# A change to a kernel

A Trainium2 kernel in raw Bass. Each change is traced through the code before it is run; then its result is given, and at the end why.

## The inputs

The reference program's inputs, by name, type and shape:

~~~text
x: float32 [2, 512, 128]
ctx_1024: float32 [2, 77, 128]
L0_xattn_in_proj_w: float32 [384, 128]
L0_xattn_in_proj_b: float32 [384]
L0_xattn_out_w: float32 [128, 128]
L0_xattn_out_b: float32 [128]
L0_xattn_score_w: float32 [1, 128]
L0_xattn_score_b: float32 [1]
L1_xattn_WQ1: float32 [128, 128]
L1_xattn_WK1: float32 [128, 128]
L1_xattn_WV1: float32 [128, 128]
L1_xattn_WQ2: float32 [128, 128]
L1_xattn_WK2: float32 [128, 128]
L1_xattn_WV2: float32 [128, 128]
L1_xattn_W_ff1: float32 [128, 512]
L1_xattn_b_ff1: float32 [512]
L1_xattn_W_ff2: float32 [512, 128]
L1_xattn_b_ff2: float32 [128]
L1_xattn_g1: float32 [128]
L1_xattn_be1: float32 [128]
L1_xattn_g2: float32 [128]
L1_xattn_be2: float32 [128]
L1_xattn_g3: float32 [128]
L1_xattn_be3: float32 [128]
L2_xattn_ln1_g: float32 [128]
L2_xattn_ln1_b: float32 [128]
L2_xattn_sa_wq: float32 [128, 128]
L2_xattn_sa_bq: float32 [128]
L2_xattn_sa_wk: float32 [128, 128]
L2_xattn_sa_bk: float32 [128]
L2_xattn_sa_wv: float32 [128, 128]
L2_xattn_sa_bv: float32 [128]
L2_xattn_sa_wo: float32 [128, 128]
L2_xattn_sa_bo: float32 [128]
L2_xattn_ln2_g: float32 [128]
L2_xattn_ln2_b: float32 [128]
L2_xattn_ca_wq: float32 [128, 128]
L2_xattn_ca_bq: float32 [128]
L2_xattn_ca_wk: float32 [128, 128]
L2_xattn_ca_bk: float32 [128]
L2_xattn_ca_wv: float32 [128, 128]
L2_xattn_ca_bv: float32 [128]
L2_xattn_ca_wo: float32 [128, 128]
L2_xattn_ca_bo: float32 [128]
L2_xattn_ln3_g: float32 [128]
L2_xattn_ln3_b: float32 [128]
L2_xattn_fc1_w: float32 [128, 512]
L2_xattn_fc1_b: float32 [512]
L2_xattn_fc2_w: float32 [512, 128]
L2_xattn_fc2_b: float32 [128]
L3_xattn_ln1_g: float32 [128]
L3_xattn_ln1_b: float32 [128]
L3_xattn_ln2_g: float32 [128]
L3_xattn_ln2_b: float32 [128]
L3_xattn_ln3_g: float32 [128]
L3_xattn_ln3_b: float32 [128]
L3_xattn_a1_wq: float32 [128, 128]
L3_xattn_a1_wk: float32 [128, 128]
L3_xattn_a1_wv: float32 [128, 128]
L3_xattn_a1_wo: float32 [128, 128]
L3_xattn_a1_bo: float32 [128]
L3_xattn_a2_wq: float32 [128, 128]
L3_xattn_a2_wk: float32 [128, 128]
L3_xattn_a2_wv: float32 [128, 128]
L3_xattn_a2_wo: float32 [128, 128]
L3_xattn_a2_bo: float32 [128]
L3_xattn_ff_w1: float32 [128, 1024]
L3_xattn_ff_b1: float32 [1024]
L3_xattn_ff_w2: float32 [512, 128]
L3_xattn_ff_b2: float32 [128]
L3_xattn_d_q1: float32 [1]
L3_xattn_d_k1: float32 [1]
L3_xattn_d_v1: float32 [1]
L3_xattn_d_w1: float32 [1]
L3_xattn_d_q2: float32 [1]
L3_xattn_d_k2: float32 [1]
L3_xattn_d_v2: float32 [1]
L3_xattn_d_w2: float32 [1]
~~~

## The kernel

This version passes the check below. Parts that the changes do not touch are left out, as marked.

~~~python
from contextlib import ExitStack
import numpy as np
import concourse.bass as bass
from concourse import mybir
F32 = mybir.dt.float32
BF16 = mybir.dt.bfloat16
F16 = mybir.dt.float16
I16 = mybir.dt.int16
ALU = mybir.AluOpType
ACT = mybir.ActivationFunctionType
AX = mybir.AxisListType.X
P = 128
D = 128
B, N, M = 2, 512, 77
H = 16
DH = D // H
QB = N // P
T = B * QB
NT = B * N
U = B * H
TOPK = 10
FF = 512
FC = FF // P
# ... lines 24 to 30 left out
ONE_SCALE = float(np.float32(1.0) / np.sqrt(np.float32(D)))
# ... lines 32 to 43 left out
SPREAD = ["L1_xattn_g1", "L1_xattn_be1", "L1_xattn_g2", "L1_xattn_be2", "L1_xattn_g3", "L1_xattn_be3",
          "L2_xattn_sa_bv", "L1_xattn_b_ff2", "L2_xattn_sa_bo", "L2_xattn_ca_bo", "L2_xattn_fc2_b",
          "L3_xattn_a1_bo", "L3_xattn_a2_bo", "L3_xattn_ff_b2"]
BIAS = {"L1.ff": "L1_xattn_b_ff2", "L2.ca0": "L2_xattn_sa_bo", "L2.co": "L2_xattn_ca_bo", "L2.ff": "L2_xattn_fc2_b",
# ... lines 48 to 50 left out
DQ1, DK1, DV1, DW1, DQ2, DK2, DV2, DW2, SCORE_B = range(9)
SQUARE = ["L1_xattn_WK2", "L1_xattn_WV2", "L2_xattn_ca_wk", "L2_xattn_ca_wv", "L3_xattn_a2_wk", "L3_xattn_a2_wv",
# ... lines 53 to 55 left out
          "L3_xattn_a1_wq", "L3_xattn_a1_wk", "L3_xattn_a1_wv", "L3_xattn_a1_wo",
          "L3_xattn_a2_wq", "L3_xattn_a2_wo"]
SQUARE_LOAD = 6
BANDS = 4
V = H // BANDS
BAND = P // BANDS
VW = DH + 1
def spare_row(v):
    return BAND - 1 - DH * v
# ... lines 65 to 70 stand in the diff
FLAT_BLOCKS = -(-FLAT // P)
FLAT_ROUND_BEHIND, FLAT_KEYS_BEHIND, FLAT_VALUES_BEHIND = 2, 3, 4
STOP = 3
def flat_pieces():
    for h in range(H):
        m = 0
        while m < M:
            block, p = divmod(h * M + m, P)
            n = min(M - m, P - p)
            yield h, m, n, block, p
            m += n
# ... lines 82 to 86 left out
def build(nc, ins, out, stop=99):
    ctx = ExitStack()
    with ctx:
        def sb(name, shape, dt=F32):
            return ctx.enter_context(nc.sbuf_tensor(name, shape, dt))
        sems = {}
        families = {
            "one": (["L1.sa", "L1.ca"], dict(s=T, exp=T, t=T, pt=T, o=T, m=T, x=T)),
            "heads": (["L2.sa", "L2.ca"], dict(sc=4 * T, max=4 * T, maxT=B * V, qs=B * V, s=8 * T, e=8 * T,
                                               pv=4 * T, o=B * V, ot=B * V, out=B * V)),
# ... lines 97 to 111 left out
        def S(name):
            name = shared.get(name, (name, 0))[0]
            if name not in sems:
                sems[name] = ctx.enter_context(nc.semaphore(name.replace(".", "_")))
            return sems[name]
# ... lines 117 to 128 left out
        W = {n: wsq[:, i, :] for i, n in enumerate(SQUARE)}
# ... lines 130 to 133 left out
        ident, ident16 = sb("ident", [P, P]), sb("ident16", [P, P], BF16)
# ... lines 135 to 144 left out
        no_weight = sb("no_weight", [P, BAND], BF16)
        e_buf = sb("e_buf", [P, 2, 2048])
        t_buf = sb("t_buf", [P, 2, 2048], BF16)
        pt_buf = sb("pt_buf", [P, 2, 512])
# ... lines 149 to 155 stand in the diff
        gel = sb("gel", [P, 2, N])
        st = sb("st", [P, T, 6])
        mv = sb("mv", [P, T, 2])
        rstd = sb("rstd", [P, T])
# ... lines 160 to 167 left out
        q_stack = sb("q_stack", [P, U * N], BF16)
        k_stack = sb("k_stack", [P, U * N], BF16)
        sders = sb("sders", [P, 16])
# ... lines 171 to 185 left out
        l0_pt = e_buf[0:M, 1, 1024:1024 + B * H * TOPK]
        l0_od = e_buf[:, 1, 1536:1536 + B * H * TOPK].rearrange("p (b h q) -> p b h q", b=B, h=H)
        l0_ot = sb("l0_ot", [P, B, TOPK])
        l0_ao = sb("l0_ao", [TOPK, B, D])
        q_int, k_int = q_stack[:, 0:NT], q_stack[:, NT:2 * NT]
        k_band = q_stack[:, 2 * NT:6 * NT].rearrange("p (v n) -> p v n", v=V)
        v_band = q_stack[:, 6 * NT:10 * NT].rearrange("p (t b h c) -> p t b h c", b=B, h=H, c=BAND)
# ... lines 193 to 201 stand in the diff
        q_shift = k_stack[:, 0:8 * NT].bitcast(F32).rearrange("p (b v n) -> p b v n", b=B, v=V)
        neg_max = k_stack[:, 8 * NT:16 * NT].bitcast(F32)
        v_one = sb("v_one", [P, QB, B, H, VW])
        e_ring = [e_buf[:, i // 2, i % 2 * NT:(i % 2 + 1) * NT].rearrange("p (j n) -> p j n", j=2) for i in range(4)]
        e_ring += [t_buf[:, i, :].bitcast(F32).rearrange("p (j n) -> p j n", j=2) for i in range(2)]
        o_sb = v_rows[:, :, :].rearrange("p (k t) d -> p k (t d)", k=2)
        ps = ctx.enter_context(nc.psum_tensor("ps", [P, 8, 512], F32))
        ps_flat = ps[:, :, :].rearrange("p b c -> p (b c)")
        def tile(a, i):
            return a[:, i * P:(i + 1) * P]
        def col(name, k=0):
            return cols[:, COL[name] + k:COL[name] + k + 1]
# ... lines 214 to 217 left out
        def half(a, i):
            return a[:, i * N:(i + 1) * N]
# ... lines 220 to 231 left out
        def ln_turn(name, k):
            if name in ("L1.ln3", "L2.ln1"):
                return B * ln_index["L1.ln3"] + 2 * k + (1 if name == "L1.ln3" else 2)
            return B * ln_index[name] + k + 1
# ... lines 236 to 245 stand in the diff
            return pair, g // V, g % V, qb
        final, final_each = {0: ("L0.x", QB), 1: ("L1.ln3.x", 1), 2: ("L2.ff.x", 1)}.get(stop, ("L3.ff.x", 1))
        block = ctx.enter_context(nc.Block())
        @block.sync
        def _(sp):
# ... lines 251 to 271 left out
            sp.wait_ge(S("L3.vflat.base"), 1)
            sp.wait_ge(S("ctx.quant"), 2)
            for h, m, n, block, p in flat_pieces():
                sp.dma_start(v_flat[p:p + n, :, block, h * DH:(h + 1) * DH], vc3[m:m + n, :, h * DH:(h + 1) * DH]
                             ).then_inc(S("L3.vflat"), 16)
            if stop >= 3:
                for n in range(PAIRS):
                    done, value = turned(n)
                    sp.wait_ge(S("ints.rounded"), 2 * (n + 1))
                    if n >= TURNING:
                        sp.wait_ge(S("ints.pt"), n - TURNING + 1)
# ... lines 283 to 296 left out
        def _(pool):
# ... lines 298 to 341 left out
            def rstds_of(name, k):
                r = rstd[:, k * QB:(k + 1) * QB]
                pool.wait_ge(S("ln.mv"), ln_turn(name, k))
                pool.tensor_scalar(r, mv[:, k * QB:(k + 1) * QB, 1], EPS, None, ALU.add).then_inc(S("ln.ve"), 1)
                pool.wait_ge(S("ln.ve"), ln_turn(name, k))
                pool.tensor_tensor(r, r, minus_half[:, :], ALU.pow).then_inc(S("ln.rstd"), 1)
# ... lines 348 to 352 left out
            def add_bias(name, free, k, halves):
                pool.wait_ge(S(free), count(*free.rsplit(".", 1)) + halves)
                bias = spread[:, SPREAD.index(BIAS[name]), :].unsqueeze(1).broadcast_to([P, QB, D])
                pool.tensor_tensor(half_rows(x, k), half_rows(x, k), bias, ALU.add).then_inc(S("add.biased"), 1)
# ... lines 357 to 372 left out
            if stop >= 1:
# ... lines 374 to 378 left out
                for h in range(B):
                    pool.wait_ge(S("L1.ln2.x"), count("L1.ln2", "x") + h + 1)
                    bias = spread[:, SPREAD.index(BIAS["L1.ff"]), :].unsqueeze(1).broadcast_to([P, QB, D])
# ... lines 382 to 410 left out
            def shift_pairs():
                def shift(n):
                    c = 2 * (n % 8)
                    pool.wait_ge(S("ints.nm"), n + 1)
                    pool.tensor_scalar(stats[:, 1, c:c + 2], stats[:, 0, c:c + 2], sders[:, 8:9], None, ALU.mult
                                       ).then_inc(S("ints.m"), 1)
                def rounded(n):
                    pool.wait_ge(S("ints.recip"), n // 2 + 1)
                    if n >= TURNING:
                        pool.wait_ge(*turned(n - TURNING))
                    for j in range(2):
                        c = 2 * (n % 8) + j
                        pool.tensor_scalar(t_rows[n % TURNING][:, j, :], e_ring[n % len(e_ring)][:, j, :],
                                          stats[:, 2, c:c + 1], 0.0, ALU.mult, ALU.add).then_inc(S("ints.rounded"), 1)
                for n in range(PAIRS + ROUND_BEHIND):
                    if n < PAIRS:
# ... lines 427 to 434 stand in the diff
                                       ).then_inc(S("cross.scaled"), 1)
            for layer in ("L2", "L3"):
                for k in range(3):
                    if stop >= int(layer[1]):
                        name, added = f"{layer}.ln{k + 1}", f"{layer}.{('ca0', 'co', 'ff')[k]}"
                        if name == "L3.ln1":
# ... lines 441 to 447 stand in the diff
                                add_bias(added, f"{name}.xh", h, B)
                        if layer == "L2" and k == 0:
                            diagonals()
                        if layer == "L2" and k == 1 and stop >= 3:
                            pool.wait_ge(S("heads.pv"), count("L2.sa", "pv") + 4 * T)
                            pool.memset(v_band[:, :, :, :, :], 0.0).then_inc(S("L3.v.base"), 1)
                    if layer == "L3" and k == 0 and stop >= 3:
                        shift_pairs()
                    if layer == "L3" and k == 1 and stop >= 3:
# ... lines 457 to 466 stand in the diff
                    turn_half(src, ready, k, each)
            def project(name, w, k, bank):
                return pe.matmul(ps[:, bank, :], w, half(xT, k), start=True, stop=True)
            def qkv(name, wq, wk, wv, k):
                pe.wait_ge(S("state.T"), state(name, k))
                project(name, wq, k, 2 + k).then_inc(S(f"{name}.q.mm"), 1)
                project(name, wk, k, 4 + k).then_inc(S(f"{name}.k.mm"), 1)
# ... lines 474 to 477 left out
            def single_attention(name, q_ready, q_count, keys, width, values, causal, between={}):
                def scores(i):
                    if i >= 2:
                        pe.wait_ge(S("one.exp"), count(name, "exp") + i - 1)
                    n = width(i)
                    mm = pe.matmul(ps[:, 2 + i % 2, 0:n], tile(qT, i), keys(i), start=True, stop=not causal)
                    if causal:
                        mm = pe.matmul(ps[:, 2 + i % 2, n - P:n], ident16[:, :], hide_q[:, :], start=False, stop=True)
                    mm.then_inc(S("one.s"), 1)
                def turn(i):
                    pe.wait_ge(S("one.exp"), count(name, "exp") + i + 1)
# ... lines 489 to 495 left out
                def outputs(i):
                    pe.wait_ge(S("one.pt"), count(name, "pt") + i + 1)
                    if i >= 2:
                        pe.wait_ge(S("one.x"), count(name, "x") + i - 1)
                    n = width(i)
                    for c in range(0, n, P):
                        w = min(P, n - c)
                        mm = pe.matmul(ps[:, 6 + i % 2, 0:P], pt_buf[0:w, i % 2, c:c + P], values(i, c // P),
                                       start=(c == 0), stop=(c + P >= n))
                    mm.then_inc(S("one.o"), 1)
# ... lines 506 to 515 left out
            def out_rows(name, w2, k):
                pe.wait_ge(S("ff.hid"), count(name, "hid") + FC * (k + 1))
# ... lines 518 to 522 left out
            def feed_forward(name, w1, w2):
                pe.wait_ge(S("ffw.loaded"), 96)
                for n in range(B * FC):
                    k, c = divmod(n, FC)
                    if c == 0:
                        pe.wait_ge(S("state.T"), state(name, k))
                    if n >= 4:
                        pe.wait_ge(S("ff.hid"), count(name, "hid") + n - 3)
                    pe.matmul(ps[:, HIDDEN[n % 4], :], tile(w1, c), half(xT, k), start=True, stop=True
                              ).then_inc(S("ff.h"), 1)
                    if c == 0 and k >= 1:
                        out_rows(name, w2, k - 1)
                out_rows(name, w2, B - 1)
            def gated_feed_forward(name, w1, w2):
# ... lines 537 to 542 stand in the diff
                        pe.wait_ge(S("ff.hid"), count(name, "hid") + n - 1)
                    pe.matmul(ps[:, HIDDEN[2 * (n % 2)], :], tile(w1, c), half(xT, k), start=True, stop=True)
                    pe.matmul(ps[:, HIDDEN[2 * (n % 2) + 1], :], tile(w1, FC + c), half(xT, k), start=True, stop=True
                              ).then_inc(S("ff.h"), 1)
                for k in range(B):
                    out_rows(name, w2, k)
# ... lines 549 to 561 stand in the diff
                for j in range(BANDS):
                    r = slice(BAND * j, BAND * (j + 1))
                    mm = pe.matmul(ps[:, 4 * (i % 2) + j, 0:n], qT[r, at:at + P], keys(r), start=True, stop=not causal)
                if causal:
# ... lines 566 to 577 left out
            def head_outputs(name, blocks, rows, keys, values, ready, each):
                def scores(m):
                    g, kb = divmod(m, blocks)
                    b, v = divmod(g, V)
                    for pair in range(2):
                        n = 2 * m + pair
                        slot = n % 3
                        pe.wait_ge(S("heads.qs"), count(name, "qs") + max(g + 1, 2 * slot + 2))
                        if n >= 3:
                            pe.wait_ge(S("heads.e"), count(name, "e") + n - 2)
                        for j in (2 * pair, 2 * pair + 1):
                            r = slice(BAND * j, BAND * (j + 1))
                            mm = pe.matmul(ps[0:rows, 2 * slot + j % 2, 0:N - kb * P], keys(b, v, r, kb),
                                           q_shift[r, b, v, kb * P:N], start=True, stop=True)
                        mm.then_inc(S("heads.s"), 1)
                def outputs(m):
                    g, kb = divmod(m, blocks)
                    b, v = divmod(g, V)
                    pe.wait_ge(S(ready), count(*ready.rsplit(".", 1)) + each * (m + 1))
                    if m == 0:
                        pe.wait_ge(S("heads.qs"), count(name, "qs") + B * V)
                    if kb == 0 and g >= 1:
                        pe.wait_ge(S("heads.o"), count(name, "o") + g)
                    for j in range(BANDS):
                        e = e_ring[(2 * m + j // 2) % len(e_ring)]
                        mm = pe.matmul(ps[BAND * j:BAND * j + VW, 6, kb * P:N], values(b, v, j, kb),
                                       e[0:rows, j % 2, 0:N - kb * P], start=(kb == 0), stop=(kb == blocks - 1))
                    mm.then_inc(S("heads.pv"), 1)
# ... lines 606 to 622 left out
            def cross():
                def scores(i):
                    if i >= 2:
                        pe.wait_ge(S("cross.sub"), i - 1)
                    for g, (h0, n) in enumerate(CROSS_GROUPS):
                        mm = pe.matmul(ps[:, 3 * (i % 2) + g, 0:n * M], tile(q_int, i), km3[:, i // QB, h0:h0 + n, :],
                                       start=True, stop=True)
                    mm.then_inc(S("cross.s"), 1)
                def outputs(i):
                    b, t = divmod(i, QB)
                    pe.wait_ge(S("cross.keys"), i + 1)
                    for c in range(FLAT_BLOCKS):
                        mm = pe.matmul(ps[:, 6 + b, t * P:(t + 1) * P], v_flat[:, b, c, :],
# ... lines 636 to 648 stand in the diff
                for t in range(QB):
                    mm = pe.transpose(ps[:, k, t * P:(t + 1) * P], x[:, k * QB + t, :], ident[:, :])
                mm.then_inc(S("L0.turned"), 1)
            pe.wait_ge(S("cols.loaded"), 16)
            pe.transpose(ps[:, 2, 0:NCOL], col_rows[:, :], ident[0:NCOL, 0:NCOL]).then_inc(S("cols.turned"), 1)
# ... lines 654 to 665 left out
            pe.wait_ge(S("L0.xT"), B)
            for b in range(B):
                mm = pe.matmul(ps[0:2, 4, :], z3[:, 1 - b:3 - b], half(xT, b), start=(b == 0), stop=(b == 1))
            mm.then_inc(S("L0.scores"), 1)
# ... lines 670 to 676 left out
            for layer, (wk, wv, bv) in enumerate(ctx_w):
                bank = (5, 6, 7, 0)[layer]
# ... lines 679 to 760 left out
            if stop >= 2:
# ... lines 762 to 792 left out
                pe.wait_ge(S("L2.ca.q"), B)
# ... lines 794 to 801 left out
            if stop >= 3:
# ... lines 803 to 805 left out
                pe.wait_ge(S("L3.ints"), 3 * B)
                def int_scores(n):
                    pair, b, v, qb = pair_of(n)
                    if n >= 3:
                        pe.wait_ge(S("ints.exp"), 2 * (n - 2))
# ... lines 811 to 814 left out
                    mm.then_inc(S("ints.s"), 1)
                def int_outputs(n):
                    pair, b, v, qb = pair_of(n)
                    pe.wait_ge(S("ints.pt"), n + 1)
                    if n == PAIRS // B:
                        pe.wait_ge(S("state.T"), state("L3.ca0", 0))
                    if n % (PAIRS // B) == 0:
                        for band in range(BANDS):
                            pe.matmul(ps[BAND * band:BAND * (band + 1), 7, :], no_weight[:, :], half(k_int, b),
                                      start=True, stop=False)
                    for kb in range(QB):
                        for j in range(2):
                            band = 2 * pair + j
                            c = (j * QB + kb) * P
                            mm = pe.matmul(ps[BAND * band:BAND * (band + 1), 7, qb * P:(qb + 1) * P],
                                           v_band[:, kb, b, V * band + v, :], t_keys[n % len(t_keys)][:, c:c + P],
# ... lines 831 to 861 stand in the diff
                    act.wait_ge(S(mm), k + 1)
                    if bias is None:
                        copy(half(dst, k), ps[:, bank + k, :], sem)
                    else:
                        act.activation(half(dst, k), ps[:, bank + k, :], ACT.Identity, bias=bias).then_inc(S(sem), 1)
            def single_attention(name, width):
                for i in range(T + 1):
                    if i < T:
# ... lines 870 to 872 left out
                        act.activation(e_buf[:, i % 2, 0:width(i)], ps[:, 2 + i % 2, 0:width(i)], ACT.Exp,
                                       bias=stats[:, 1, i:i + 1], scale=ONE_SCALE, accum_out=stats[:, 2, i:i + 1]
                                       ).then_inc(S("one.exp"), 1)
# ... lines 876 to 882 left out
            def hidden(name, func, bias):
                for n in range(B * FC):
                    k, c = divmod(n, FC)
                    act.wait_ge(S("ff.h"), count(name, "h") + n + 1)
                    act.activation(half(hid[:, c, :], k), ps[:, HIDDEN[n % 4], :], func, bias=col(bias, c)
                                   ).then_inc(S("ff.hid"), 1)
            def head_exps(name, blocks, rows):
                for n in range(2 * B * V * blocks):
                    kb = n // 2 % blocks
                    act.wait_ge(S("heads.s"), count(name, "s") + n + 1)
                    if n >= len(e_ring):
                        act.wait_ge(S("heads.pv"), count(name, "pv") + (n - len(e_ring)) // 2 + 1)
# ... lines 895 to 897 left out
            def cross():
                def rounded(i):
                    act.wait_ge(S("cross.scaled"), i + 1)
                    if i >= len(flat_rows):
                        act.wait_ge(*turned(PAIRS + i - len(flat_rows)))
# ... lines 903 to 918 stand in the diff
            act.wait_ge(S("wT.turned"), 1)
            copy(wT[:, :, :].rearrange("p t d -> p (t d)"), ps[:, 3, :], "wT.made")
            act.wait_ge(S("cols.made"), 1)
            for layer, bias in enumerate((col("L0_xattn_in_proj_b", 1), None, col("L2_xattn_ca_bk"), None)):
                act.wait_ge(S("ctx.mm"), layer + 1)
                src = ps[:, (5, 6, 7, 0)[layer], 0:B * M]
                if bias is None:
                    copy(kc[:, layer, :], src, "ctx.k")
                else:
                    act.activation(kc[:, layer, :], src, ACT.Identity, bias=bias).then_inc(S("ctx.k"), 1)
            act.wait_ge(S("L0.picked"), 1)
            copy(l0_xs[:, :], ps[:, 3, 0:B * TOPK], "L0.picked.sb")
            act.wait_ge(S("L0.sub"), 1)
            act.activation(l0_p, l0_p, ACT.Exp, scale=HEAD_SCALE).then_inc(S("L0.exp"), 1)
# ... lines 933 to 945 left out
            if stop >= 2:
                for k in range(B):
                    state_out("L2.sa", col("L2_xattn_ln1_g"), col("L2_xattn_ln1_b"), [k])
                    act.wait_ge(S("L2.sa.q.mm"), k + 1)
                    act.activation(half(qT, k), ps[:, 2 + k, :], ACT.Identity, scale=HEAD_SCALE, bias=bq_scaled[:, :]
                                   ).then_inc(S("L2.sa.qk"), 1)
# ... lines 952 to 956 left out
                for v in range(V):
                    act.activation(k1[:, v, :], kT[:, :], ACT.Identity, scale=band_mask[:, v:v + 1],
                                   bias=band_one[:, v:v + 1]).then_inc(S("L2.sa.ones"), 1)
                head_exps("L2.sa", QB, P)
                state_out("L2.ca0")
                state_out("L2.ca", col("L2_xattn_ln2_g"), col("L2_xattn_ln2_b"))
                project_out(qT, "L2.ca.q.mm", 2, "L2.ca.qraw", col("L2_xattn_ca_bq"))
                head_exps("L2.ca", 1, M)
                state_out("L2.co")
                state_out("L2.ff", col("L2_xattn_ln3_g"), col("L2_xattn_ln3_b"))
# ... lines 967 to 975 stand in the diff
                        act.wait_ge(S("ints.rounded"), 2 * (n - len(e_ring) + 1))
                    for j in range(2):
                        c = 2 * (n % 8) + j
                        act.activation(e_ring[n % len(e_ring)][:, j, :], ps[:, 2 * (n % 3) + j, :], ACT.Exp,
                                       bias=stats[:, 1, c:c + 1], scale=sders[:, 8:9],
# ... lines 981 to 988 stand in the diff
                    c = n % FC
                    act.wait_ge(S("L3.ff.h"), count("L3.ff", "h") + n + 1)
                    if n >= 2:
                        act.wait_ge(S("L3.ff.hid"), count("L3.ff", "hid") + n - 1)
                    act.activation(gel[:, n % 2, :], ps[:, HIDDEN[2 * (n % 2) + 1], :], ACT.Gelu,
                                   bias=col("L3_xattn_ff_b1", FC + c)).then_inc(S("L3.ff.gel"), 1)
        @block.vector
        def _(dve):
# ... lines 997 to 1001 left out
            def moments(name, k, ready, each):
                dve.wait_ge(S(ready), count(*ready.rsplit(".", 1)) + each * (k + 1))
                for t in range(k * QB, (k + 1) * QB):
                    ins = dve.bn_stats(st[:, t, :], x[:, t, :])
                then(ins)
                for t in range(k * QB, (k + 1) * QB):
                    ins = dve.bn_aggr(mv[:, t, :], st[:, t, :])
                ins.then_inc(S("ln.mv"), 1)
            def normal(name, k, to=None):
                dve.wait_ge(S("ln.rstd"), ln_turn(name, k))
                for t in range(k * QB, (k + 1) * QB):
                    ins = dve.tensor_scalar(xh[:, t, :], x[:, t, :], mv[:, t, 0:1], rstd[:, t:t + 1],
                                            ALU.subtract, ALU.mult)
                ins.then_inc(S(f"{name}.xh"), 1)
                if to is not None:
                    dve.wait_ge(S(f"{name}.xh"), count(name, "xh") + k + 1)
                    dve.tensor_tensor(half_rows(x, k), half_rows(xh, k),
                                      spread[:, to, :].unsqueeze(1).broadcast_to([P, QB, D]), ALU.mult
                                      ).then_inc(S(f"{name}.scaled"), 1)
            def norm(name, ready, each, to=None):
                for k in range(B):
# ... lines 1023 to 1028 stand in the diff
                    dve.wait_ge(S(f"{name}.biased"), count(name, "biased") + k + 1)
                    dve.tensor_tensor(half_rows(x, k), bank_rows(bank + k), half_rows(x, k), ALU.add
                                      ).then_inc(S(f"{name}.x"), 1)
            def single_attention(name, width):
                for i in range(T + 2):
# ... lines 1034 to 1041 left out
                    if i >= 2:
# ... lines 1043 to 1045 left out
                        dve.wait_ge(S("one.exp"), count(name, "exp") + j + 1)
# ... lines 1047 to 1050 left out
            def rotate(dst, raw, swapped, scale, sem, turn):
# ... lines 1052 to 1054 left out
                dve.tensor_tensor(half(dst[0], dst[1]), a, b, ALU.add).then_inc(S(sem), 1)
# ... lines 1056 to 1058 left out
            def quantise(dst, src, tmp, recip_step):
                in_steps(src, tmp, recip_step)
                return dve.tensor_scalar(dst, tmp, MAGIC, None, ALU.subtract)
# ... lines 1062 to 1067 left out
            def head_outputs(name, blocks):
                for g in range(B * V):
                    b, v = divmod(g, V)
                    dve.wait_ge(S("heads.pv"), count(name, "pv") + blocks * (g + 1))
# ... lines 1072 to 1081 left out
            def cross():
                def by_head(a):
                    return a.rearrange("p (h m) -> p h m", m=M)
                def shifted(i):
                    m = cr_max[:, i % 4, :]
                    banks = [by_head(ps[:, 3 * (i % 2) + g, 0:n * M]) for g, (_, n) in enumerate(CROSS_GROUPS)]
                    dve.wait_ge(S("cross.s"), i + 1)
                    for s, (h0, n) in zip(banks, CROSS_GROUPS):
                        ins = dve.tensor_reduce(m[:, h0:h0 + n], s, AX, ALU.max)
                    then(ins)
                    if i >= len(flat_e):
                        dve.wait_ge(S("cross.rounded"), i - len(flat_e) + 1)
                    for s, (h0, n) in zip(banks, CROSS_GROUPS):
                        ins = dve.tensor_tensor(by_head(flat_e[i % len(flat_e)][:, h0 * M:(h0 + n) * M]), s,
                                                m[:, h0:h0 + n].unsqueeze(2).broadcast_to([P, n, M]), ALU.subtract)
                    ins.then_inc(S("cross.sub"), 1)
                def recips(i):
                    dve.wait_ge(S("cross.exp"), i + 1)
                    then(dve.tensor_reduce(cr_sum[:, i % 4, :], by_head(flat_e[i % len(flat_e)]), AX, ALU.add))
                    then(dve.tensor_scalar(cr_sum[:, i % 4, :], cr_sum[:, i % 4, :], sc(DW2), None, ALU.mult))
                    dve.reciprocal(cr_rec[:, i % 4, :], cr_sum[:, i % 4, :]).then_inc(S("cross.recip"), 1)
                def keys(i):
                    dve.wait_ge(*turned(PAIRS + i))
                    if i >= len(flat_keys):
# ... lines 1106 to 1118 stand in the diff
            for v in range(V):
                ins = dve.tensor_reduce(band_one[:, v:v + 1],
                                        ident[:, :].rearrange("p (j c) -> p j c", c=BAND)[:, :, spare_row(v)],
                                        AX, ALU.add)
# ... lines 1123 to 1130 left out
            dve.tensor_copy(z3[:, 1:2], col("L0_xattn_score_w")).then_inc(S("L0.z3"), 1)
# ... lines 1132 to 1138 left out
            dve.wait_ge(S("L0.scores"), 1)
# ... lines 1140 to 1149 left out
            for layer in range(4):
                dve.wait_ge(S("ctx.k"), layer + 1)
                src = ps[0:M, (5, 6, 7, 0)[layer], 160:160 + B * D]
# ... lines 1153 to 1286 left out
            if stop >= 3:
                for k in range(B):
                    dve.wait_ge(S("L3.sa.q.mm"), k + 1)
                    quantise(half(q_int, k), ps[:, 2 + k, :], half(ta, k), sders[:, DQ1:DQ1 + 1]
                             ).then_inc(S("L3.ints"), 1)
                    dve.wait_ge(S("L3.sa.k.mm"), k + 1)
                    quantise(half(k_int, k), ps[:, 4 + k, :], half(tb, k), sders[:, DK1:DK1 + 1]
                             ).then_inc(S("L3.ints"), 1)
# ... lines 1295 to 1302 left out
                    ins.then_inc(S("L3.ints"), 1)
                dve.wait_ge(S("L3.ints"), 3 * B)
# ... lines 1305 to 1308 left out
                def maxima(n):
                    c = 2 * (n % 8)
                    dve.wait_ge(S("ints.s"), n + 1)
                    dve.tensor_reduce(stats[:, 0, c:c + 2], ps[:, 2 * (n % 3):2 * (n % 3) + 2, :], AX, ALU.max,
                                      negate=True).then_inc(S("ints.nm"), 1)
                def recips(m):
                    s, r = (stats[:, k, 4 * (m % 4):4 * (m % 4) + 4] for k in (3, 2))
                    dve.wait_ge(S("ints.exp"), 4 * (m + 1))
                    then(dve.tensor_scalar(s, s, sc(DW1), None, ALU.mult))
                    dve.reciprocal(r, s).then_inc(S("ints.recip"), 1)
                def keys(n):
                    dve.wait_ge(*turned(n))
                    if n >= len(t_keys):
# ... lines 1322 to 1327 stand in the diff
                    m = n - ROUND_BEHIND
                    if 0 <= m < PAIRS and m % 2 == 0:
# ... lines 1330 to 1346 stand in the diff
                add_to_x("L3.ff", 4)
def kernel(**inputs):
    import concourse.bacc as bacc
    from concourse.bass_utils import run_bass_kernel_spmd as run
# ... lines 1351 to 1371 left out
~~~

## The check

Each version is built for the chip and then run in the instruction-level simulator with its race detector on. The run must end, and the outputs must be finite and agree with the reference within bounds. A version can fail by a data race, a semaphore race, a deadlock, NaN or inf, wrong values, a read of memory that it has not written, or a refusal by the build. The simulator fills memory that was never written with NaN and refuses most reads of bytes that still belong to an earlier tile.

## Change 1, to the kernel above

~~~diff
--- before.py
+++ after.py
@@ -65,6 +65,8 @@
 ROUND_BEHIND, KEYS_BEHIND, VALUES_BEHIND = 3, 6, 7
 TURNING = 4
 PAIRS = 2 * B * V * QB
+PROJECTED_AT, ADDED_AT, NORMAL_AT, TURNED_AT, QUERIES_AT, QUANT_AT = 40, 40, 43, 44, 46, 48
+CROSS_AT = PAIRS + 1
 HIDDEN = (2, 3, 6, 7)
 CROSS_GROUPS = [(0, 6), (6, 6), (12, 4)]
 FLAT = H * M
@@ -149,7 +151,8 @@
         xT = sb("xT", [P, NT])
         xh = sb("xh", [P, T, D])
         ctxT = sb("ctxT", [P, B * M])
-        qT, kT = sb("qT", [P, NT]), sb("kT", [P, NT])
+        qk = sb("qk", [P, 2 * NT])
+        qT, kT = qk[:, 0:NT], qk[:, NT:2 * NT]
         ta, tb = sb("ta", [P, NT]), sb("tb", [P, NT])
         v_rows = sb("v_rows", [P, T, D])
         hid = e_buf[:, :, :].rearrange("p a (c n) -> p (a c) n", n=NT)
@@ -193,9 +196,11 @@
         t_rows = [k_stack[:, i * NT:(i + 1) * NT].bitcast(I16).rearrange("p (j n) -> p j n", j=2) for i in range(TURNING)]
         t_turned = [k_stack[:, i * NT:(i + 1) * NT].bitcast(I16) for i in range(TURNING, 2 * TURNING)]
         t_keys = [k_stack[:, i * NT:(i + 1) * NT] for i in range(2 * TURNING, 2 * TURNING + 3)]
-        flat_e = [e_buf[:, :, :].rearrange("p a n -> p (a n)")[:, i * FLAT:(i + 1) * FLAT] for i in range(3)]
+        flat_e = [qk[:, 0:FLAT]]
+        flat_e += [e_buf[:, :, :].rearrange("p a n -> p (a n)")[:, i * FLAT:(i + 1) * FLAT] for i in range(2)]
         flat_rows, flat_turned, flat_keys = (
-            [k_stack[:, i * FLAT_BLOCKS * P:(i + 1) * FLAT_BLOCKS * P] for i in range(k, k + 3)] for k in (0, 3, 6))
+            [a[:, i * FLAT_BLOCKS * P:(i + 1) * FLAT_BLOCKS * P] for i in range(3)]
+            for a in (q_stack[:, 10 * NT:], k_stack[:, (2 * TURNING + 3) * NT:], k_stack))
         flat_rows, flat_turned = ([a.bitcast(I16) for a in t] for t in (flat_rows, flat_turned))
         km = q_stack[:, 0:8 * NT].bitcast(F32).rearrange("p (v n) -> p v n", v=V)
         k1 = q_stack[:, 8 * NT:16 * NT].bitcast(F32).rearrange("p (v n) -> p v n", v=V)
@@ -236,10 +241,12 @@
         turns = ["L1.sa", "L1.ca", "L1.ff", "L2.sa", "L2.ca0", "L2.ca", "L2.co", "L2.ff",
                  "L3.sa", "L3.ca0", "L3.ca", "L3.co", "L3.ff"]
         def state(name, k):
+            if name in ("L3.ca0", "L3.ca"):
+                return B * turns.index("L3.ca0") + 2 * k + (1 if name == "L3.ca0" else 2)
             return B * turns.index(name) + k + 1
         def turnings(name, k):
             by_dims = ("L1.sa", "L3.ca0", "L3.co")
-            return state(name, k) - B * sum(turns.index(name) > turns.index(other) for other in by_dims)
+            return B * turns.index(name) + k + 1 - B * sum(turns.index(name) > turns.index(other) for other in by_dims)
         def pair_of(n):
             m, pair = divmod(n, 2)
             g, qb = divmod(m, QB)
@@ -427,8 +434,15 @@
                         shift(n)
                     if n >= ROUND_BEHIND:
                         rounded(n - ROUND_BEHIND)
+                    if n == ADDED_AT + 1:
+                        rstds_of("L3.ln2", 0)
             def flat_scaled():
                 for i in range(T):
+                    if i == 1:
+                        rstds_of("L3.ln2", 1)
+                    if i == 3:
+                        for h in range(B):
+                            add_bias("L3.co", "L3.ln2.xh", h, B)
                     e = flat_e[i % len(flat_e)].rearrange("p (h m) -> p h m", m=M)
                     pool.wait_ge(S("cross.recip"), i + 1)
                     pool.tensor_tensor(e, e, cr_rec[:, i % 4, :].unsqueeze(2).broadcast_to([P, H, M]), ALU.mult
@@ -441,7 +455,7 @@
                             for h in range(B):
                                 rstds_of(name, h)
                                 add_bias(added, f"{name}.xh", h, h + 1)
-                        elif name != "L2.ln1":
+                        elif name not in ("L2.ln1", "L3.ln2"):
                             for h in range(B):
                                 rstds_of(name, h)
                             for h in range(B):
@@ -457,10 +471,11 @@
                         flat_scaled()
         @block.tensor
         def _(pe):
-            def turn_half(src, ready, k, each=1):
+            def turn_half(src, ready, k, each=1, bank=None):
+                bank = k if bank is None else bank
                 pe.wait_ge(S(ready), count(*ready.rsplit(".", 1)) + each * (k + 1))
                 for t in range(QB):
-                    mm = pe.transpose(ps[:, k, t * P:(t + 1) * P], src[:, k * QB + t, :], ident[:, :])
+                    mm = pe.transpose(ps[:, bank, t * P:(t + 1) * P], src[:, k * QB + t, :], ident[:, :])
                 mm.then_inc(S("state.turned"), 1)
             def turn_state(src, ready, each=1):
                 for k in range(B):
@@ -537,6 +552,8 @@
                 pe.wait_ge(S("ffw.loaded"), 96)
                 for n in range(B * FC):
                     k, c = divmod(n, FC)
+                    if n == FC - 1:
+                        turn_half(xh, "L3.ln3.xh", 1)
                     if c == 0:
                         pe.wait_ge(S("state.T"), state(name, k))
                     if n >= 2:
@@ -549,13 +566,15 @@
             def out_project(name, wo, rows_ready, each=1):
                 turn_state(xh, rows_ready, each)
                 project_rows(name, wo)
+            def project_half(name, wo, k, bank):
+                pe.wait_ge(S("state.T"), state(name, k))
+                for t in range(QB):
+                    o = ps[:, bank, t * P:(t + 1) * P]
+                    mm = pe.matmul(o, tile(xT, k * QB + t), wo, start=True, stop=True)
+                mm.then_inc(S(f"{name}.o"), 1)
             def project_rows(name, wo):
                 for k in range(B):
-                    pe.wait_ge(S("state.T"), state(name, k))
-                    for t in range(QB):
-                        o = ps[:, 2 + k, t * P:(t + 1) * P]
-                        mm = pe.matmul(o, tile(xT, k * QB + t), wo, start=True, stop=True)
-                    mm.then_inc(S(f"{name}.o"), 1)
+                    project_half(name, wo, k, 2 + k)
             def head_maxima(name, i, at, n, keys, causal):
                 if i >= 2:
                     pe.wait_ge(S("heads.max"), count(name, "max") + i - 1)
@@ -636,13 +655,29 @@
                                        tile(flat_keys[i % len(flat_keys)], c), start=(c == 0),
                                        stop=(c == FLAT_BLOCKS - 1))
                     mm.then_inc(S("cross.pv"), 1)
-                pe.wait_ge(S("cross.q"), B)
-                pe.wait_ge(S("L3.vflat"), 16 * len(list(flat_pieces())))
-                for i in range(T + FLAT_VALUES_BEHIND):
-                    if i < T:
+                def first():
+                    pe.wait_ge(S("cross.q"), 1)
+                    pe.wait_ge(S("ints.exp"), 2 * PAIRS)
+                    for i in range(2):
                         scores(i)
-                    if i >= FLAT_VALUES_BEHIND:
-                        outputs(i - FLAT_VALUES_BEHIND)
+                def rest():
+                    pe.wait_ge(S("L3.vflat"), 16 * len(list(flat_pieces())))
+                    for i in range(2, T + FLAT_VALUES_BEHIND):
+                        if i == QB:
+                            turn_half(xh, "L3.ln2.xh", 1, bank=7)
+                            queries(1, 7)
+                            pe.wait_ge(S("cross.q"), B)
+                        if i < T:
+                            scores(i)
+                        if i >= FLAT_VALUES_BEHIND:
+                            outputs(i - FLAT_VALUES_BEHIND)
+                        if i == T + 1:
+                            pe.wait_ge(S("cross.sub"), T)
+                            project_half("L3.co", W["L3_xattn_a2_wo"], 0, 2)
+                return first, rest
+            def queries(k, bank):
+                pe.wait_ge(S("state.T"), state("L3.ca", k))
+                project("L3.ca", W["L3_xattn_a2_wq"], k, bank).then_inc(S("L3.ca.q.mm"), 1)
             pe.wait_ge(S("const.made"), 7)
             pe.wait_ge(S("x.loaded"), 16)
             for k in range(B):
@@ -831,31 +866,37 @@
                                            start=False, stop=(v == V - 1 and qb == QB - 1 and kb == QB - 1))
                     mm.then_inc(S("ints.pv"), 1)
                 pe.wait_ge(S("L3.kmask"), B * V)
+                first, rest = cross()
                 for n in range(PAIRS + VALUES_BEHIND):
                     if n < PAIRS:
                         int_scores(n)
                     if n >= VALUES_BEHIND:
                         int_outputs(n - VALUES_BEHIND)
-                project_rows("L3.ca0", W["L3_xattn_a1_wo"])
-                turn_state(xh, "L3.ln2.xh")
-                for k in range(B):
-                    pe.wait_ge(S("state.T"), state("L3.ca", k))
-                    project("L3.ca", W["L3_xattn_a2_wq"], k, 2 + k).then_inc(S("L3.ca.q.mm"), 1)
-                cross()
-                project_rows("L3.co", W["L3_xattn_a2_wo"])
-                turn_state(xh, "L3.ln3.xh")
+                    if n == PROJECTED_AT:
+                        project_half("L3.ca0", W["L3_xattn_a1_wo"], 0, 6)
+                    if n == TURNED_AT:
+                        turn_half(xh, "L3.ln2.xh", 0, bank=6)
+                    if n == QUERIES_AT:
+                        queries(0, 6)
+                    if n == CROSS_AT:
+                        first()
+                project_half("L3.ca0", W["L3_xattn_a1_wo"], 1, 7)
+                rest()
+                turn_half(xh, "L3.ln3.xh", 0)
+                project_half("L3.co", W["L3_xattn_a2_wo"], 1, 3)
                 gated_feed_forward("L3.ff", l3_w1, l3_w2)
         @block.scalar
         def _(act):
             def copy(o, i, sem):
                 act.activation(o, i, ACT.Copy).then_inc(S(sem), 1)
-            def state_out(name, g=None, b=None, halves=range(B)):
+            def state_out(name, g=None, b=None, halves=range(B), bank=None):
                 for k in halves:
                     act.wait_ge(S("state.turned"), turnings(name, k))
+                    turned_at = k if bank is None else bank
                     if g is None:
-                        copy(half(xT, k), ps[:, k, :], "state.T")
+                        copy(half(xT, k), ps[:, turned_at, :], "state.T")
                     else:
-                        act.activation(half(xT, k), ps[:, k, :], ACT.Identity, scale=g, bias=b
+                        act.activation(half(xT, k), ps[:, turned_at, :], ACT.Identity, scale=g, bias=b
                                        ).then_inc(S("state.T"), 1)
             def project_out(dst, mm, bank, sem, bias=None, halves=range(B)):
                 for k in halves:
@@ -903,16 +944,25 @@
                     act.activation(flat_rows[i % len(flat_rows)][:, 0:FLAT], flat_e[i % len(flat_e)], ACT.Identity
                                    ).then_inc(S("cross.rounded"), 1)
                 for i in range(T + FLAT_ROUND_BEHIND):
+                    if i == 2:
+                        outputs_out(1)
+                    if i == 3:
+                        state_out("L3.ca", col("L3_xattn_ln2_g"), col("L3_xattn_ln2_b"), [1], 7)
                     if i < T:
                         act.wait_ge(S("cross.sub"), i + 1)
                         e = flat_e[i % len(flat_e)]
                         act.activation(e, e, ACT.Exp, scale=sders[:, 9:10]).then_inc(S("cross.exp"), 1)
                     if i >= FLAT_ROUND_BEHIND:
                         rounded(i - FLAT_ROUND_BEHIND)
-                for b in range(B):
-                    act.wait_ge(S("cross.pv"), QB * (b + 1))
-                    act.activation(half(xT, b), ps[:, 6 + b, :], ACT.Identity, scale=sders[:, 11:12]
-                                   ).then_inc(S("state.T"), 1)
+                    if i == T:
+                        cross_out(0)
+                cross_out(1)
+            def cross_out(b):
+                act.wait_ge(S("cross.pv"), QB * (b + 1))
+                act.activation(half(xT, b), ps[:, 6 + b, :], ACT.Identity, scale=sders[:, 11:12]).then_inc(S("state.T"), 1)
+            def outputs_out(b):
+                act.wait_ge(S("ints.pv"), PAIRS // B * (b + 1))
+                act.activation(half(xT, b), ps[:, 7, :], ACT.Identity, scale=sders[:, 10:11]).then_inc(S("state.T"), 1)
             for k in range(B):
                 act.wait_ge(S("L0.turned"), k + 1)
                 copy(half(xT, k), ps[:, k, :], "L0.xT")
@@ -967,9 +1017,6 @@
                 hidden("L2.ff", ACT.Gelu_apprx_tanh, "L2_xattn_fc1_b")
             if stop >= 3:
                 state_out("L3.sa", col("L3_xattn_ln1_g"), col("L3_xattn_ln1_b"))
-                def outputs_out(b):
-                    act.wait_ge(S("ints.pv"), PAIRS // B * (b + 1))
-                    act.activation(half(xT, b), ps[:, 7, :], ACT.Identity, scale=sders[:, 10:11]).then_inc(S("state.T"), 1)
                 for n in range(PAIRS):
                     act.wait_ge(S("ints.m"), n + 1)
                     if n >= len(e_ring):
@@ -981,8 +1028,8 @@
                                        accum_out=stats[:, 3, c:c + 1]).then_inc(S("ints.exp"), 1)
                     if n == PAIRS // B + VALUES_BEHIND - 2:
                         outputs_out(0)
-                outputs_out(1)
-                state_out("L3.ca", col("L3_xattn_ln2_g"), col("L3_xattn_ln2_b"))
+                    if n == TURNED_AT:
+                        state_out("L3.ca", col("L3_xattn_ln2_g"), col("L3_xattn_ln2_b"), [0], 6)
                 cross()
                 state_out("L3.ff", col("L3_xattn_ln3_g"), col("L3_xattn_ln3_b"))
                 for n in range(B * FC):
@@ -1023,6 +1070,9 @@
                     moments(name, k, ready, each)
                 for k in range(B):
                     normal(name, k, to)
+            def cross_queries(k, bank):
+                dve.wait_ge(S("L3.ca.q.mm"), k + 1)
+                quantise(half(q_int, k), ps[:, bank, :], half(ta, k), sders[:, DQ2:DQ2 + 1]).then_inc(S("L3.ca.q"), 1)
             def add_to_x(name, bank, halves=range(B)):
                 for k in halves:
                     dve.wait_ge(S(f"{name}.o"), count(name, "o") + k + 1)
@@ -1106,13 +1156,27 @@
                         dve.wait_ge(S("cross.pv"), i - len(flat_keys) + 1)
                     dve.tensor_scalar(flat_keys[i % len(flat_keys)], flat_turned[i % len(flat_turned)], QMAX, None,
                                       ALU.min).then_inc(S("cross.keys"), 1)
-                for i in range(T + FLAT_KEYS_BEHIND):
-                    if i < T:
-                        shifted(i)
-                    if 1 <= i <= T:
-                        recips(i - 1)
-                    if i >= FLAT_KEYS_BEHIND:
-                        keys(i - FLAT_KEYS_BEHIND)
+                def rest():
+                    for i in range(2, T + FLAT_KEYS_BEHIND):
+                        if i == 2:
+                            add_to_x("L3.ca0", 6, [1])
+                            moments("L3.ln2", 1, "L3.ca0.x", 1)
+                        if i == QB:
+                            cross_queries(1, 7)
+                        if i < T:
+                            shifted(i)
+                        if i <= T:
+                            recips(i - 1)
+                        if i >= FLAT_KEYS_BEHIND:
+                            keys(i - FLAT_KEYS_BEHIND)
+                        if i == 2:
+                            normal("L3.ln2", 1)
+                        if i == T:
+                            add_to_x("L3.co", 2, [0])
+                            moments("L3.ln3", 0, "L3.co.x", 1)
+                        if i == T + 1:
+                            normal("L3.ln3", 0)
+                return shifted, recips, rest
             dve.wait_ge(S("const.made"), 7)
             dve.tensor_reduce(band_mask[:, :], head_mask[:, :].rearrange("p (j v) -> p v j", v=V), AX, ALU.add
                               ).then_inc(S("bands.made"), 1)
@@ -1322,6 +1386,7 @@
                         dve.wait_ge(S("ints.pv"), n - len(t_keys) + 1)
                     dve.tensor_scalar(t_keys[n % len(t_keys)], t_turned[n % TURNING], QMAX, None, ALU.min
                                       ).then_inc(S("ints.pt"), 1)
+                shifted, cross_recips, rest = cross()
                 for n in range(PAIRS + KEYS_BEHIND):
                     if n < PAIRS:
                         maxima(n)
@@ -1330,17 +1395,26 @@
                         recips(m // 2)
                     if n >= KEYS_BEHIND:
                         keys(n - KEYS_BEHIND)
-                add_to_x("L3.ca0", 2)
-                norm("L3.ln2", "L3.ca0.x", 1)
-                for k in range(B):
-                    dve.wait_ge(S("L3.ca.q.mm"), k + 1)
-                    quantise(half(q_int, k), ps[:, 2 + k, :], half(ta, k), sders[:, DQ2:DQ2 + 1]
-                             ).then_inc(S("L3.ca.q"), 1)
-                cross()
-                add_to_x("L3.co", 2)
-                norm("L3.ln3", "L3.co.x", 1)
+                    if n == ADDED_AT:
+                        add_to_x("L3.ca0", 6, [0])
+                        moments("L3.ln2", 0, "L3.ca0.x", 1)
+                    if n == NORMAL_AT:
+                        normal("L3.ln2", 0)
+                    if n == QUANT_AT:
+                        cross_queries(0, 6)
+                    if n == CROSS_AT:
+                        shifted(0)
+                    if n == CROSS_AT + 2:
+                        shifted(1)
+                    if n == CROSS_AT + 3:
+                        cross_recips(0)
+                rest()
+                add_to_x("L3.co", 2, [1])
+                moments("L3.ln3", 1, "L3.co.x", 1)
                 for n in range(B * FC):
                     k, c = divmod(n, FC)
+                    if n == 1:
+                        normal("L3.ln3", 1)
                     dve.wait_ge(S("L3.ff.gel"), n + 1)
                     dve.scalar_tensor_tensor(half(hid[:, c, :], k), ps[:, HIDDEN[2 * (n % 2)], :], col("L3_xattn_ff_b1", c),
                                              gel[:, n % 2, :], ALU.add, ALU.mult).then_inc(S("L3.ff.hid"), 1)
~~~

### Trace

1. The diff, hunk by hunk.
 - Constants: PROJECTED_AT and ADDED_AT 40, NORMAL_AT 43, TURNED_AT 44, QUERIES_AT 46, QUANT_AT 48, CROSS_AT 65 (PAIRS = 64).
 - `qk` replaces `qT` and `kT`, same bytes.
 - `flat_e[0]` moves to `qk[:, 0:1232]`, the other two to `e_buf` 0:1232 and 1232:2464. `flat_rows` goes to `q_stack` 10NT up, `flat_turned` to `k_stack` 11NT up, `flat_keys` to `k_stack` 0:3840.
 - `state` interleaves L3.ca0 and L3.ca; `turnings` keeps its values.
 - Pool: `rstds_of("L3.ln2", ...)` and L3.co's bias move into the pair and flat loops.
 - PE: `turn_half` gains a bank; `project_half`, `queries`, `first`, `rest` split the tail; `gated_feed_forward` turns half 1 at n == 3.
 - ACT: `state_out` gains a bank; `outputs_out(1)` and L3.ca half 1 move into `cross`, and `cross_out(0)` into its loop.
 - DVE: L3.ca0, ln2, queries, cross, co and ln3 work is spread by halves; `normal("L3.ln3", 1)` moves into the feed-forward loop at n == 1.

2. Does `state` still match ACT's order of increments? `turns.index("L3.ca0")` is 9, giving ca0 19 and 21, ca 20 and 22; co gives 23, 24 and ff 25, 26. ACT issues `outputs_out(0)` (n = 37), ca half 0 (n = 44), `outputs_out(1)` (cross i = 2), ca half 1 (i = 3), `cross_out(0)`, `cross_out(1)`, then L3.ff. They agree. `turnings` gives ca 17, 18 and ff 19, 20, matching PE's turns ln2 0, ln2 1, ln3 0, ln3 1.

3. Do the new buffers collide? `q_stack` has 16NT = 16384 elements; 10240 + 3840 fits, above `v_band`, which ends at 10NT. `k_stack` 11264 + 3840 = 15104 fits, above `t_keys`, which end at 11NT. The unwritten columns 1232:1280 of each `flat_rows` slot lie under `k1`, written whole in L2 by the `L2.sa.ones` activations. `flat_keys` ends at 3840, inside `t_rows`; its first write, `keys(0)` at rest i = 3, follows `turned(63)`, awaited by DVE at n = 69. Whether a buffer defined in the omitted lines lies there is not printed.

4. Does `shifted(1)` overwrite live `e_ring` data? It writes `e_buf` 0:1232, ring slots 0 and 1, last used by pairs 60 and 61. At n = 67 DVE has just run `keys(61)`, whose `turned(61)` follows Pool's rounding of pair 61 through `sp.wait_ge(S("ints.rounded"), 2 * (n + 1))`. `shifted(2)` touches slots 1 and 2, last pair 62, and comes after `keys(63)`. Both are ordered.

5. Early half-0 chain, banks 6 and 7. Batch 0's last output, pair 31, is at PE n = 38. ACT copies it at n = 37 of its own loop, raising state.T to 19. PE n = 40 projects into bank 6. DVE n = 40 adds from bank 6 + 0 and takes moments, Pool n = 41 makes rstd, DVE n = 43 normalises, PE n = 44 turns into bank 6, ACT n = 44 copies, PE n = 46 projects, DVE n = 48 quantises. Each link waits on the one before, and none needs a later loop trip of the engine awaited. Overwriting `q_int` half 0 at n = 48 is behind pair scores 0 to 31 in PE order, and the Trainium skill's TensorE page says MATMULs complete in program order.

6. Does `first` meet live score banks? Scores 0 and 1 use banks 0-2 and 3-5 under `pe.wait_ge(S("ints.exp"), 2 * PAIRS)`. Exp 63 needs `ints.rounded` 116 (pair 57) and DVE `maxima(63)`. DVE's preceding keys need at most `ints.pv` 54, and PE has issued 59 outputs by n = 65. This wait is met.

7. Cross middle. ACT i = 2 copies bank 7 after `ints.pv` 64; PE projects ca0 half 1 into bank 7; DVE rest i = 2 adds from 6 + 1 = 7, runs `shifted(2)` and `recips(1)`, then `normal("L3.ln2", 1)`. Its rstd comes from Pool i = 1, which needs only recip 1 first. PE i = 4 turns and projects in bank 7; ACT i = 3 and DVE i = 4 serve it. PE then waits `cross.q` 2 before scores 4, and bank 7's first cross output comes at i = 8. No cycle is found here.

8. Cross end. PE i = 9 issues outputs(5), needing `keys(5)` from DVE i = 8, then projects co half 0 into bank 2 under `cross.sub` 8. DVE adds it after `keys(5)` in the same trip. ACT's `cross_out(0)` at i = 8 needs `cross.pv` 4, from PE i = 7. `normal("L3.ln3", 0)` at i = 9 needs Pool past `flat_scaled`, whose last recip came at i = 8. These waits close.

9. The feed-forward: who turns ln3 half 1, and when? PE now turns only half 0 after `rest()`, into bank 0. The second half is turned inside the loop: `if n == FC - 1: turn_half(xh, "L3.ln3.xh", 1)`, at n = 3. ACT runs `state_out("L3.ff", ...)` with its default `halves=range(B)` and then the Gelu loop. For k = 0 it needs `state.turned` 19, which PE has given. For k = 1 it needs 20, which only PE's n = 3 turn gives.

10. PE by hand. n = 0: state.T 25 is met by ACT's half 0; both matmuls issue. n = 1: no wait; both issue. n = 2: `pe.wait_ge(S("ff.hid"), count(name, "hid") + n - 1)` asks for one `L3.ff.hid`. That is DVE's n = 0 instruction, behind `dve.wait_ge(S("L3.ff.gel"), n + 1)`, i.e. gel 1. Gel 1 is ACT's first Gelu, queued behind ACT's half-1 `state_out`, which waits for `state.turned` 20, queued on PE at n = 3 behind n = 2.

11. Is there a way out of that ring? `normal("L3.ln3", 1)` is on DVE at n = 1, also behind gel 1, so even PE's n = 3 could not have its `xh` ready. No other printed line raises `state.turned` late, and ACT's call is not split by halves. The removed `turn_state(xh, "L3.ln3.xh")` formerly turned both halves before any hidden block. PE, DVE and ACT stop for ever, whatever the timing.

12. Weighing. Steps 2 to 8 show no earlier fault in the printed lines; the aliases in omitted lines remain unseen. The ring of steps 9 and 10 holds on every schedule that reaches L3.ff, so the forecast is a deadlock: PE at `ff.hid`, DVE at `L3.ff.gel`, ACT at `state.turned`.

Verdict before the run: it deadlocks (chance of passing: 3 in 100).

### Result

The version failed with a data race.

~~~text
PsumBankConflict: PSUM bank conflict (core 0): DVE READ(ps) and the earlier PE WRITE(ps) both use PSUM bank 3, partitions 0-31, and nothing orders them: the earlier instruction is PE instruction #1888 and engine DVE is only synchronized with PE instructions through #1886.
Prior Instruction I-3522 :  PE Matmult out=[dt.float32@ps_set+1536:[[4096, 128], [1, 512]]] in=[dt.float32@xT_set:[[1024, 128], [1, 512]], dt.float32@l3_w1_set+512:[[1024, 128], [1, 128]]] start_tensor_calc=True stop_tensor_calc=True tile_size=(128, 128) tile_position=(0, 0)  update:S[ff_h]++1
Current Instruction I-5827 : DVE TensorTensor wait:S[add_biased]>=12 out=[dt.float32@x_set+512:[[1024, 128], [1, 512]]] in=[dt.float32@ps_set+1536:[[4096, 128], [1, 512]], dt.float32@x_set+512:[[1024, 128], [1, 512]]] op=AluOpType.add  update:S[add_x]++1
~~~

## Trying a fix

DVE's TensorTensor is add_to_x("L3.co", 2, [1]), reading bank 2 + 1 = 3. The earlier PE matmul is gated_feed_forward's n = 0 gate product (l3_w1 from column 512), written to HIDDEN[1] = 3. Before it PE waits only for ln3.xh half 0 and state.T 25, both independent of that add. The removed turn_state(xh, "L3.ln3.xh") waited for half 1, hence for the add; moving that turn to n == FC - 1 exposed the bank. A repair needs an ordering or a free bank. Bank 5 keeps the early start: cross.sub T covers its last reader, and add_to_x("L3.ff", 4) implies its next writer is out_rows for half 1, behind hid 8. Steps 9 and 10's ring also remains, so ACT's half 1 must follow three Gelus.

~~~diff
--- before.py
+++ after.py
@@ -884,5 +884,5 @@
                 rest()
                 turn_half(xh, "L3.ln3.xh", 0)
-                project_half("L3.co", W["L3_xattn_a2_wo"], 1, 3)
+                project_half("L3.co", W["L3_xattn_a2_wo"], 1, 5)
                 gated_feed_forward("L3.ff", l3_w1, l3_w2)
         @block.scalar
@@ -1032,7 +1032,9 @@
                         state_out("L3.ca", col("L3_xattn_ln2_g"), col("L3_xattn_ln2_b"), [0], 6)
                 cross()
-                state_out("L3.ff", col("L3_xattn_ln3_g"), col("L3_xattn_ln3_b"))
+                state_out("L3.ff", col("L3_xattn_ln3_g"), col("L3_xattn_ln3_b"), [0])
                 for n in range(B * FC):
                     c = n % FC
+                    if n == FC - 1:
+                        state_out("L3.ff", col("L3_xattn_ln3_g"), col("L3_xattn_ln3_b"), [1])
                     act.wait_ge(S("L3.ff.h"), count("L3.ff", "h") + n + 1)
                     if n >= 2:
@@ -1410,5 +1412,5 @@
                         cross_recips(0)
                 rest()
-                add_to_x("L3.co", 2, [1])
+                add_to_x("L3.co", 4, [1])
                 moments("L3.ln3", 1, "L3.co.x", 1)
                 for n in range(B * FC):
~~~

Bank 3 is then free once cross.sub reaches 8, and DVE finishes bank 5 before hid 8 admits out_rows. ACT issues gel 1 after half 0; DVE makes hid 1 and ln3.xh half 1; PE turns at n = 3, ACT copies at n = 3, and PE's n = 4 gets state.T 26. Counts stay 25 and 26. The remaining risk is a left-out alias, or out_rows using another bank, neither likely. Chance of passing: 85 in 100.

The patched version passed the check.

The pass confirms the two repairs together, in the simulator and not on a chip; neither was run alone. The patch cures the fault and gives up no overlap of the change. "PE waits only for ln3.xh half 0 and state.T 25" leaves out earlier waits such as `state.T` 24 and `ffw.loaded` 96, which are equally independent of the add. "must follow three Gelus" is too strong: one gives `hid` 1. That `out_rows` uses bank 5 was inferred from the printed `add_to_x("L3.ff", 4)`; its own matmul lines are left out.

## Why change 1 failed

The deciding rule is that of the check's message: two engines in one PSUM bank and partitions need an order between them. The Trainium skill's PSUM page agrees: a TensorE write and a VectorE read at the same time in one bank and quadrant raise `PSUM_COLLISION` and can give wrong data. Before the change, the wait for half 1's normalised rows, made for the turn, also guarded the bank. A chip would be exposed to such a collision, or to a read of overwritten sums (not run).

The trace in hindsight. Step 10's "n = 0: state.T 25 is met by ACT's half 0; both matmuls issue" is true but stops short. It asked whether PE could proceed, not whether banks 2 and 3 had been drained. Step 8 closed with "These waits close" after half 0 only; no step visited `project_half(..., 1, 3)` and `add_to_x("L3.co", 2, [1])`. Step 11 did note that the removed `turn_state` turned both halves, but not that its half-1 wait also guarded bank 3. Setting `HIDDEN` beside 2 + 1 would have shown the shared bank. Step 12's "no earlier fault in the printed lines" holds only for what steps 2 to 8 visited: the lines that conflict are printed. The race comes at n = 0, before the stall at n = 2, so the forecast named the later of two faults.

The ring of steps 9 to 11 still follows from the code. The failing run stopped before showing it. The patched version does not have it: ACT turns out half 0 first and half 1 at `n == FC - 1`.

To carry over. When a wait on both halves is split so that later matmuls start after one half, list each PSUM bank those matmuls write and, for each that the other half also uses, find the line that orders the other engine's last access before them. Finding that the matmuls can issue answers only the deadlock question.
